# A change to a kernel

A Trainium2 kernel in raw Bass. Each change is traced through the code before it is run; then its result is given, and at the end why.

## The inputs

From the reference program:

~~~python
kernel_name = 'mk_dlrm_tower_d1_rec_r8_291c66'
~~~

The reference program's inputs, by name, type and shape:

~~~text
dense_ctx: float32 [512, 16]
ids: int32 [512, 39]
tbl_0: float32 [12500, 16]
tbl_1: float32 [12500, 16]
tbl_2: float32 [1000, 16]
tbl_3: float32 [1250, 16]
tbl_4: float32 [12500, 16]
tbl_5: float32 [125000, 16]
tbl_6: float32 [1000, 16]
tbl_7: float32 [1250, 16]
tbl_8: float32 [1250, 16]
tbl_9: float32 [1000, 16]
tbl_10: float32 [1250, 16]
tbl_11: float32 [1000, 16]
tbl_12: float32 [12500, 16]
tbl_13: float32 [12500, 16]
tbl_14: float32 [12500, 16]
tbl_15: float32 [1250, 16]
tbl_16: float32 [1000, 16]
tbl_17: float32 [12500, 16]
tbl_18: float32 [1000, 16]
tbl_19: float32 [125000, 16]
tbl_20: float32 [12500, 16]
tbl_21: float32 [1250, 16]
tbl_22: float32 [12500, 16]
tbl_23: float32 [125000, 16]
tbl_24: float32 [125000, 16]
tbl_25: float32 [1250, 16]
tbl_26: float32 [1000, 16]
tbl_27: float32 [1250, 16]
tbl_28: float32 [1000, 16]
tbl_29: float32 [1250, 16]
tbl_30: float32 [125000, 16]
tbl_31: float32 [1250, 16]
tbl_32: float32 [12500, 16]
tbl_33: float32 [125000, 16]
tbl_34: float32 [1000, 16]
tbl_35: float32 [1250, 16]
tbl_36: float32 [125000, 16]
tbl_37: float32 [12500, 16]
tbl_38: float32 [12500, 16]
W_top1: float32 [272, 512]
b_top1: float32 [512]
W_top2: float32 [512, 256]
b_top2: float32 [256]
W_top3: float32 [256, 1]
L0_rec_w0: float32 [39, 39, 128]
L0_rec_w1: float32 [39, 64, 128]
L0_rec_w2: float32 [39, 64, 128]
L0_rec_b0: float32 [128]
L0_rec_b1: float32 [128]
L0_rec_b2: float32 [128]
~~~

## The kernel

This version passes the check below. Lines that stand in the diff are not repeated here, as marked.

~~~python
from contextlib import ExitStack
import numpy as np
import concourse.bass as bass
from concourse import mybir
P = 128
B = 512
F = 39
D = 16
S = 128
HALF = S // 2
DENSE = 16
H1, H2 = 512, 256
CB = 32
N = CB * D
NCH = B // CB
QUAD = 32
FPT = P // QUAD
GAT = -(-F // FPT)
LAST = (F - FPT * (GAT - 1)) * QUAD
GBUF = 3
DELTAS = (F + 1) // 2
# ... lines 22 to 57 stand in the diff
    return (SPLIT_NUMBER[c, kind, g] - 1) % HRING
def shape_of(kind, g):
# ... lines 60 to 72 stand in the diff
        def psum(name, shape, dt=F32):
            return ctx.enter_context(nc.psum_tensor(name, shape, dt))
        def sem(name):
            return ctx.enter_context(nc.semaphore(name))
        ids_sb = sb("ids_sb", [P, NCH, GAT], I32)
        offsets_sb = sb("offsets_sb", [P, GAT], I32)
        index = sb("index", [P, NCH, GAT], I32)
        gat = sb("gat", [P, GBUF, GAT, D])
        x0_dram = nc.dram_tensor("x0_rows", [NCH, ROWS, N], F32, kind="Internal")
        x0base = sb("x0base", [R0, N])
# ... lines 83 to 95 stand in the diff
        r2 = sb("r2", [P, N])
        logit01 = sb("logit01", [P, B])
        logit2 = sb("logit2", [P, B])
        ctx_sb = sb("ctx_sb", [DENSE, B])
        wt1_sb = sb("wt1_sb", [P, 2, H1])
        wt1c_sb = sb("wt1c_sb", [DENSE, H1])
        bt1_sb = sb("bt1_sb", [P, H1 // P])
        wt2_sb = sb("wt2_sb", [P, H1 // P, H2])
        bt2_sb = sb("bt2_sb", [P, H2 // P])
        wt3_sb = sb("wt3_sb", [P, H2 // P])
        y_sb = sb("y_sb", [1, B])
        h1 = spread0[:, 0:H1 // P, :]
        h2 = spread0[:, H1 // P:H1 // P + H2 // P, :]
        base = psum("base", [P, N])
        x1 = psum("x1", [P, 2, N])
        x2 = psum("x2", [P, 2, N])
        z0 = psum("z0", [P, N])
        z1 = psum("z1", [P, N])
        z2 = psum("z2", [P, N])
        h1_sum = (z0, x1[:, 0, :], x1[:, 1, :], base)
        h2_sum = (z1, x2[:, 0, :])
        ids_in = sem("ids_in")
        index_ready = sem("index_ready")
        w0_in = sem("w0_in")
        w1_in = sem("w1_in")
        w2_in = sem("w2_in")
        bias_in = sem("bias_in")
        top_in = sem("top_in")
        gathered = [sem(f"gathered{b}") for b in range(GBUF)]
# ... lines 125 to 130 stand in the diff
        high_w_ready = sem("high_w_ready")
        low_w_ready = sem("low_w_ready")
# ... lines 133 to 138 stand in the diff
        r0_ready = sem("r0_ready")
        r1_ready = sem("r1_ready")
        r2_ready = sem("r2_ready")
        summed01 = sem("summed01")
        summed2 = sem("summed2")
        h1_done = sem("h1_done")
        h1_ready = sem("h1_ready")
        h2_done = sem("h2_done")
        h2_ready = sem("h2_ready")
        y_done = sem("y_done")
        y_ready = sem("y_ready")
        out_written = sem("out_written")
        block = ctx.enter_context(nc.Block())
        @block.sync
        def _(sp):
            def store_x0(c):
                sp.wait_ge(gathered[c % GBUF], 16 * GAT * (c // GBUF + 1))
                done = x0_stored[c % 2]
                first = x0_dram[c, 0:1, 0:1]
                full = GAT - 1
                sp.dma_start(bass.AP(first.tensor, first.offset, [[D, P], [FPT * N, full], [1, D]]),
                             gat[:, c % GBUF, 0:full, :]).then_inc(done, 16)
                tail = x0_dram[c, FPT * full:FPT * full + 1, 0:1]
                sp.dma_start(bass.AP(tail.tensor, tail.offset, [[D, LAST], [1, D]]),
                             gat[0:LAST, c % GBUF, full, :]).then_inc(done, 16)
                again = x0_dram[c, F:F + 1, 0:1]
                many = (ROWS - F) // FPT
                sp.dma_start(bass.AP(again.tensor, again.offset, [[D, P], [FPT * N, many], [1, D]]),
                             gat[:, c % GBUF, 0:many, :]).then_inc(done, 16)
            def load_base(c):
                sp.wait_ge(x0_stored[c % 2], 48 * (c // 2 + 1))
# ... lines 170 to 210 stand in the diff
            sp.dma_start(wt1c_sb[:, :], wt1[2 * P:, :]).then_inc(top_in, 16)
            sp.dma_start(bt1_sb[:, :], bt1).then_inc(top_in, 16)
            sp.dma_start(wt2_sb[:, :, :], wt2.rearrange("(t p) n -> p t n", p=P)).then_inc(top_in, 16)
            sp.dma_start(bt2_sb[:, :], bt2).then_inc(top_in, 16)
            sp.dma_start(wt3_sb[:, :], wt3).then_inc(top_in, 16)
            sp.dma_start(ctx_sb[:, :], ctxT).then_inc(top_in, 16)
# ... lines 217 to 223 stand in the diff
                    store_x0(i + 2)
            sp.wait_ge(y_ready, 1)
            sp.dma_start(out.rearrange("b o -> o b"), y_sb[:, :]).then_inc(out_written, 16)
            sp.wait_ge(out_written, 16)
        @block.gpsimd
        def _(pool):
            def gather(c, j):
                if j == 0 and c >= GBUF:
                    old = c - GBUF
                    pool.wait_ge(x0_stored[old % 2], 48 * (old // 2 + 1))
                rows = LAST if j == GAT - 1 else P
                pool.indirect_dma_start(
                    out=gat[0:rows, c % GBUF, j, :], out_offset=None, in_=table,
# ... lines 237 to 244 stand in the diff
                                   high[0:rows, h, 0:k, :].bitcast(F32), ALU.subtract).then_inc(pool_low, 1)
            pool.wait_ge(ids_in, 32)
            pool.tensor_tensor(index[:, :, :], ids_sb[:, :, :],
# ... lines 248 to 273 stand in the diff
            def take_high(c, kind, g):
# ... lines 275 to 292 stand in the diff
                    copies(x1, z0, 0, part, x1_ready)
                    return
                if c >= 1:
                    act.wait_ge(summed01, c)
                act.activation(r01[0:HALF, :], z0[HALF:S, :], ACT.Relu,
# ... lines 298 to 304 stand in the diff
                    copies(x2, z1, 1, part, x2_ready)
                    return
# ... lines 307 to 350 stand in the diff
                act.wait_ge(h1_done, m + 1)
                act.activation(h1[:, m, :], h1_sum[m][:, :], ACT.Relu,
                               bias=bt1_sb[:, m:m + 1]).then_inc(h1_ready, 1)
            for m in range(H2 // P):
                act.wait_ge(h2_done, m + 1)
                act.activation(h2[:, m, :], h2_sum[m][:, :], ACT.Relu,
                               bias=bt2_sb[:, m:m + 1]).then_inc(h2_ready, 1)
            act.wait_ge(y_done, 1)
            act.activation(y_sb[:, :], z0[0:1, :], ACT.Copy).then_inc(y_ready, 1)
        @block.vector
        def _(dve):
            def free_slot(c, kind, g):
                n = NUMBER[c, kind, g] - RING
# ... lines 364 to 377 stand in the diff
                                  base[0:rows, :].unsqueeze(1).to_broadcast([rows, k, N]),
                                  ALU.mult).then_inc(prod_done, 1)
# ... lines 380 to 386 stand in the diff
                free_slot(c, kind, g)
                rows, k = shape_of(kind, g)
                dve.tensor_tensor(prod[0:rows, slot(c, kind, g), :, :],
                                  spread[0:rows, c % 2, g, :].unsqueeze(1).to_broadcast([rows, k, N]),
                                  x[0:rows, :, :], ALU.mult).then_inc(prod_done, 1)
            def sum01(c):
                dve.wait_ge(r0_ready, c + 1)
                dve.wait_ge(r1_ready, c + 1)
                dve.tensor_reduce(logit01[:, c * CB:(c + 1) * CB], r01[:, :].rearrange("p (b d) -> p b d", d=D),
                                  AX.X, ALU.add).then_inc(summed01, 1)
            def sum2(c):
# ... lines 398 to 484 stand in the diff
            pe.wait_ge(summed2, NCH)
            for m in range(H1 // P):
                pe.matmul(h1_sum[m][:, :], wt1_sb[:, 1, m * P:(m + 1) * P], logit2[:, :],
                          start=False, stop=True).then_inc(h1_done, 1)
            for m in range(H2 // P):
                for k in range(H1 // P):
                    if m == 0:
                        pe.wait_ge(h1_ready, k + 1)
                    last = pe.matmul(h2_sum[m][:, :], wt2_sb[:, k, m * P:(m + 1) * P], h1[:, k, :],
                                     start=(k == 0), stop=(k == H1 // P - 1))
                last.then_inc(h2_done, 1)
            for k in range(H2 // P):
                pe.wait_ge(h2_ready, k + 1)
# ... lines 498 to 512 stand in the diff
    a = {k: np.asarray(v) for k, v in inputs.items()}
    fields = np.arange(F)
    h_of = np.tile(fields, (DELTAS, 1))
    k_of = np.stack([(fields + d) % F for d in range(DELTAS)])
    w0 = a["L0_rec_w0"]
    w0b = first_rows(w0, h_of, k_of).reshape(DPT, F, T0, S).copy()
    w0b[0, :, 0, :] = 0
    starts = np.cumsum([0] + [a[f"tbl_{f}"].shape[0] for f in range(F)])[:F]
    ids = np.zeros((NCH, CB, GAT * FPT), np.int32)
    ids[:, :, :F] = a["ids"].reshape(NCH, CB, F)
    offsets = np.zeros(GAT * FPT, np.int32)
    offsets[:F] = starts
    arrays = {
        "ids": ids.reshape(NCH, CB, GAT, FPT).transpose(3, 1, 0, 2).reshape(P, NCH * GAT),
        "offsets": np.repeat(offsets.reshape(GAT, FPT).T, QUAD, axis=0),
# ... lines 528 to 535 stand in the diff
        "wt2": a["W_top2"],
        "bt2": a["b_top2"].reshape(-1, P).T,
        "wt3": a["W_top3"].reshape(-1, P).T,
        "ctxT": a["dense_ctx"].T,
    }
    arrays = {f"{k}_dram": np.ascontiguousarray(v) for k, v in arrays.items()}
    nc = bacc.Bacc("TRN2", target_bir_lowering=False, num_devices=1)
# ... lines 543 to 549 stand in the diff
~~~

## The check

Each version is built for the chip and then run in the instruction-level simulator with its race detector on. The run must end, and the outputs must be finite and agree with the reference within bounds. A version can fail by a data race, a semaphore race, a deadlock, NaN or inf, wrong values, a read of memory that it has not written, or a refusal by the build. The simulator fills memory that was never written with NaN and refuses most reads of bytes that still belong to an earlier tile.

## Change 1, to the kernel above

~~~diff
--- before.py
+++ after.py
@@ -22,36 +22,61 @@
 DPT = P // F
 T0 = -(-DELTAS // DPT)
 R0 = DPT * F
-R0_LAST = (DELTAS - (T0 - 1) * DPT) * F
-ROWS = F + FPT * (-(-(DELTAS - 1) // FPT))
+R0_LAST = (DPT - (DPT * T0 - DELTAS)) * F
+ROWS = F + DELTAS - 1
 G0 = -(-T0 // 2)
 G1 = GAT
 RING = 8
-HRING = 3
-EARLY = 7
-PIECES = ((0, 3), (3, 7), (7, 10))
-SPLIT = {"L0": (1,), "L2": (0, 2, 4, 6, 8), "L1": (1, 3, 5, 7, 9)}
+HRING = 4
+EARLY = 6
+LAST_EARLY = 4
+RELU0_AFTER = (3, 3, 5)
+PIECES = ((0, 3), (3, 6), (6, 10))
+SPLIT = {"L0": (1,), "L2": (1, 2, 3, 5, 6, 8, 9), "L1": (1, 2, 4, 5, 7, 9)}
+ON_DVE = {("L2", 2): 3, ("L2", 3): 3, ("L2", 8): 4, ("L2", 9): 4}
+FIRST_GATHERS = {("L1", 1): 3, ("L1", 4): 3, ("L1", 7): 4}
+GATHERS_AFTER = {("L2", 1): 5, ("L2", 6): 5}
 ALU = mybir.AluOpType
 ACT = mybir.ActivationFunctionType
 AX = mybir.AxisListType
 F32 = mybir.dt.float32
 F32R = mybir.dt.float32r
 I32 = mybir.dt.int32
-def groups_of(i):
+def early_of(i):
+    return LAST_EARLY if i == NCH - 1 else EARLY
+def stages_of(i):
     out = []
+    early = early_of(i)
     if i < NCH:
-        out += [(i, "L0", g) for g in range(G0)]
+        out.append((i, "L0", range(G0)))
     if i >= 1:
-        out += [(i - 1, "L2", g) for g in range(EARLY)]
+        out.append((i - 1, "L2", range(early)))
     if i < NCH:
-        out += [(i, "L1", g) for g in range(G1)]
+        out.append((i, "L1", range(G1)))
     if i >= 1:
-        out += [(i - 1, "L2", g) for g in range(EARLY, G1)]
+        out.append((i - 1, "L2", range(early, G1)))
     return out
-ORDER = [x for i in range(NCH + 1) for x in groups_of(i)]
+def finish_order(kind, gs):
+    out = []
+    for g in gs:
+        if g not in SPLIT[kind]:
+            out.append(g)
+        if g - 1 in gs and g - 1 in SPLIT[kind]:
+            out.append(g - 1)
+    if gs[-1] in SPLIT[kind]:
+        out.append(gs[-1])
+    return out
+STAGES = [x for i in range(NCH + 1) for x in stages_of(i)]
+ORDER = [(c, kind, g) for c, kind, gs in STAGES for g in gs]
 NUMBER = {x: n + 1 for n, x in enumerate(ORDER)}
-SPLITS = [x for x in ORDER if x[2] in SPLIT[x[1]] and x not in groups_of(0)]
+DONE = {x: n + 1 for n, x in enumerate((c, kind, g) for c, kind, gs in STAGES for g in finish_order(kind, gs))}
+SPLITS = [x for x in ORDER if x[2] in SPLIT[x[1]]]
 SPLIT_NUMBER = {x: n + 1 for n, x in enumerate(SPLITS)}
+POOL_NUMBER = {x: n + 1 for n, x in enumerate(x for x in SPLITS if x[1:] not in ON_DVE)}
+DVE_NUMBER = {x: n + 1 for n, x in enumerate(x for x in SPLITS if x[1:] in ON_DVE)}
+LOWS_AFTER = {}
+for x in DVE_NUMBER:
+    LOWS_AFTER.setdefault(min(NUMBER[x] + ON_DVE[x[1:]], len(ORDER)), []).append(x)
 def slot(c, kind, g):
     return (NUMBER[c, kind, g] - 1) % RING
 def split_slot(c, kind, g):
@@ -60,13 +85,13 @@
     if kind == "L0":
         return (R0_LAST, 1) if g == G0 - 1 else (R0, 2)
     return (LAST, 2) if g == G1 - 1 else (P, 2)
-def tile_order(kind):
-    if kind == "L0":
-        return list(range(G0))
-    return list(SPLIT[kind]) + [g for g in range(G1) if g not in SPLIT[kind]]
-def place(kind, g):
-    return 2 * tile_order(kind).index(g)
-def tower_kernel(nc, ids, offsets, table, w0a, w0b, w1, w2, biases, wt1, bt1, wt2, bt2, wt3, ctxT, out):
+def whole(kind):
+    return [g for g in range(G1) if g not in SPLIT[kind]]
+def gathers_after(i, kind, g):
+    return FIRST_GATHERS.get((kind, g), 0) if i == 0 else GATHERS_AFTER.get((kind, g), 0)
+def stage_end(c, kind):
+    return max(DONE[c, kind, g] for g in range(G0 if kind == "L0" else G1))
+def tower_kernel(nc, ids, offsets, table, w0a, w0b, w1, w1_split, w2, w2_split, biases, wt1, bt1, wt2, bt2, wt3, ctxT, out):
     with ExitStack() as ctx:
         def sb(name, shape, dt=F32):
             return ctx.enter_context(nc.sbuf_tensor(name, shape, dt))
@@ -83,13 +108,16 @@
         spread0 = sb("spread0", [P, T0, N])
         spread = sb("spread", [P, 2, G1, N])
         w0_sb = sb("w0_sb", [R0, T0, S])
-        w0m_sb = sb("w0m_sb", [R0, T0, S])
-        w1_sb = sb("w1_sb", [P, 2 * G1, S])
-        w2_sb = sb("w2_sb", [P, 2 * G1, S])
+        w1_sb = sb("w1_sb", [P, 2 * len(whole("L1")), S])
+        w2_sb = sb("w2_sb", [P, 2 * len(whole("L2")), S])
         high_w = {k: sb(f"high_w_{k}", [P, 2 * len(SPLIT[k]), S], F32R) for k in SPLIT}
         low_w = {k: sb(f"low_w_{k}", [P, 2 * len(SPLIT[k]), S], F32R) for k in SPLIT}
+        n1, n2 = 2 * len(SPLIT["L1"]) * S // N, -(-2 * len(SPLIT["L2"]) * S // N)
+        w1_part = spread[:, 1, 0:n1, :].rearrange("p g n -> p (g n)")
+        w2_part = spread[:, 1, n1:n1 + n2, :].rearrange("p g n -> p (g n)")[:, 0:2 * len(SPLIT["L2"]) * S]
         bias_sb = sb("bias_sb", [S, 3])
         prod = sb("prod", [P, RING, 2, N])
+        w0_mirror = prod[0:R0, 0, :, :].rearrange("p k n -> p (k n)")[:, 0:T0 * S]
         high = sb("high", [P, HRING, 2, N], F32R)
         low = sb("low", [P, HRING, 2, N], F32R)
         r01 = sb("r01", [P, N])
@@ -125,6 +153,7 @@
         x0_stored = [sem(f"x0_stored{b}") for b in range(2)]
         base_in = sem("base_in")
         base_ready = sem("base_ready")
+        spread0_first = sem("spread0_first")
         spread0_in = sem("spread0_in")
         spread_in = [[sem(f"spread_in{p}_{b}") for b in range(2)] for p in range(len(PIECES))]
         w0_folded = sem("w0_folded")
@@ -133,6 +162,7 @@
         prod_done = sem("prod_done")
         high_ready = sem("high_ready")
         pool_low = sem("pool_low")
+        dve_low = sem("dve_low")
         mm_done = sem("mm_done")
         x1_ready = sem("x1_ready")
         x2_ready = sem("x2_ready")
@@ -170,41 +200,48 @@
                 if c >= 1:
                     sp.wait_ge(base_ready, c)
                 row = x0_dram[c, 0:1, 0:1]
-                sp.dma_start(x0base[:, :], bass.AP(row.tensor, row.offset, [[0, DPT], [N, F], [1, N]])
-                             ).then_inc(base_in, 16)
-            def load_spread0(c):
+                for j in range(DPT):
+                    sp.dma_start(x0base[j * F:(j + 1) * F, :], bass.AP(row.tensor, row.offset, [[N, F], [1, N]])
+                                 ).then_inc(base_in, 16)
+            def load_spread0(c, at, end, done):
                 if c >= 1:
                     sp.wait_ge(prod_done, NUMBER[c - 1, "L0", G0 - 1])
                 for j in range(DPT):
-                    many = len(range(j, DELTAS, DPT))
-                    row = x0_dram[c, j:j + 1, 0:1]
-                    src = bass.AP(row.tensor, row.offset, [[N, F], [DPT * N, many], [1, N]])
-                    sp.dma_start(spread0[j * F:(j + 1) * F, 0:many, :], src).then_inc(spread0_in, 16)
+                    many = min(end, DELTAS - j * T0) - at
+                    row = x0_dram[c, j * T0 + at:j * T0 + at + 1, 0:1]
+                    src = bass.AP(row.tensor, row.offset, [[N, F], [1, many * N]])
+                    sp.dma_start(spread0[j * F:(j + 1) * F, at:at + many, :].rearrange("p t n -> p (t n)"), src
+                                 ).then_inc(done, 16)
             def load_spread(c, p):
                 at, end = PIECES[p]
+                if c == 1 and p == 0:
+                    sp.wait_ge(low_w_ready, 3)
                 if c >= 2:
                     sp.wait_ge(prod_done, NUMBER[c - 2, "L2", end - 1])
-                for q in (0, 2, 1, 3):
-                    many = len(range(FPT * at + q, min(F, FPT * end), FPT))
-                    row = x0_dram[c, FPT * at + q:FPT * at + q + 1, 0:1]
-                    src = bass.AP(row.tensor, row.offset, [[0, QUAD], [FPT * N, many], [1, N]])
-                    sp.dma_start(spread[q * QUAD:(q + 1) * QUAD, c % 2, at:at + many, :], src
-                                 ).then_inc(spread_in[p][c % 2], 16)
+                for q in range(FPT):
+                    many = min(end, F - q * G1) - at
+                    row = x0_dram[c, q * G1 + at:q * G1 + at + 1, 0:1]
+                    src = bass.AP(row.tensor, row.offset, [[0, QUAD], [1, many * N]])
+                    sp.dma_start(spread[q * QUAD:(q + 1) * QUAD, c % 2, at:at + many, :].rearrange("p g n -> p (g n)"),
+                                 src).then_inc(spread_in[p][c % 2], 16)
             sp.dma_start(ids_sb[:, :, :], ids).then_inc(ids_in, 16)
             sp.dma_start(offsets_sb[:, :], offsets).then_inc(ids_in, 16)
             sp.dma_start(w0_sb[:, :, :], w0a).then_inc(w0_in, 16)
-            sp.dma_start(w0m_sb[:, :, :], w0b).then_inc(w0_in, 16)
+            sp.dma_start(w0_mirror, w0b).then_inc(w0_in, 16)
             sp.dma_start(bias_sb[:, :], biases).then_inc(bias_in, 16)
+            sp.dma_start(w1_part, w1_split).then_inc(w1_in, 16)
+            sp.dma_start(w2_part, w2_split).then_inc(w2_in, 16)
             sp.dma_start(w1_sb[:, :, :], w1).then_inc(w1_in, 16)
+            sp.dma_start(w2_sb[:, :, :], w2).then_inc(w2_in, 16)
             store_x0(0)
             load_base(0)
-            load_spread0(0)
+            load_spread0(0, 0, 2, spread0_first)
+            load_spread0(0, 2, T0, spread0_in)
             for p in range(len(PIECES)):
                 load_spread(0, p)
-            sp.dma_start(w2_sb[:, :, :], w2).then_inc(w2_in, 16)
             store_x0(1)
             load_base(1)
-            load_spread0(1)
+            load_spread0(1, 0, T0, spread0_in)
             for p in range(len(PIECES)):
                 load_spread(1, p)
             sp.dma_start(wt1_sb[:, :, :], wt1[0:2 * P, :].rearrange("(t p) n -> p t n", p=P)).then_inc(top_in, 16)
@@ -217,7 +254,7 @@
             store_x0(2)
             for i in range(1, NCH - 1):
                 load_base(i + 1)
-                load_spread0(i + 1)
+                load_spread0(i + 1, 0, T0, spread0_in)
                 for p in range(len(PIECES)):
                     load_spread(i + 1, p)
                 if i + 2 < NCH:
@@ -237,8 +274,7 @@
                     in_offset=bass.IndirectOffsetOnAxis(ap=index[0:rows, c, j:j + 1], axis=0),
                 ).then_inc(gathered[c % GBUF], 16)
             def take_low(c, kind, g):
-                n = SPLIT_NUMBER[c, kind, g]
-                pool.wait_ge(high_ready, n)
+                pool.wait_ge(high_ready, SPLIT_NUMBER[c, kind, g])
                 rows, k = shape_of(kind, g)
                 h = split_slot(c, kind, g)
                 pool.tensor_tensor(low[0:rows, h, 0:k, :], prod[0:rows, slot(c, kind, g), 0:k, :],
@@ -248,26 +284,26 @@
                                offsets_sb[:, :].unsqueeze(1).to_broadcast([P, NCH, GAT]), ALU.add
                                ).then_inc(index_ready, 1)
             pool.wait_ge(index_ready, 1)
-            for c in range(GBUF):
+            for c in range(2):
                 for j in range(GAT):
                     gather(c, j)
-            for i in range(1, NCH + 1):
+            for i in range(NCH + 1):
                 ahead = [(i + 2, j) for j in range(GAT)] if i + 2 < NCH else []
-                for x in groups_of(i):
-                    if x in SPLIT_NUMBER:
-                        take_low(*x)
-                        if ahead:
-                            gather(*ahead.pop(0))
+                for c, kind, gs in stages_of(i):
+                    for g in gs:
+                        if (c, kind, g) in POOL_NUMBER:
+                            take_low(c, kind, g)
+                        for _ in range(gathers_after(i, kind, g)):
+                            if ahead:
+                                gather(*ahead.pop(0))
                 assert not ahead
         @block.scalar
         def _(act):
-            def split_weights(kind, w):
-                n = 2 * len(SPLIT[kind])
-                at = place(kind, SPLIT[kind][0])
-                rows = R0 if kind == "L0" else P
-                act.activation(high_w[kind][0:rows, :, :], w[0:rows, at:at + n, :], ACT.Copy).then_inc(high_w_ready, 1)
+            def split_weights(kind, rows, w):
+                act.activation(high_w[kind][0:rows, :, :].rearrange("p t s -> p (t s)"), w, ACT.Copy
+                               ).then_inc(high_w_ready, 1)
             def take_base(c):
-                act.wait_ge(base_in, 16 * (c + 1))
+                act.wait_ge(base_in, 16 * DPT * (c + 1))
                 if c >= 1:
                     act.wait_ge(prod_done, NUMBER[c - 1, "L0", G0 - 1])
                 act.activation(base[0:R0, :], x0base[:, :], ACT.Copy).then_inc(base_ready, 1)
@@ -275,18 +311,21 @@
                 n = SPLIT_NUMBER[c, kind, g]
                 act.wait_ge(prod_done, NUMBER[c, kind, g])
                 if n > HRING:
-                    act.wait_ge(mm_done, NUMBER[SPLITS[n - 1 - HRING]])
+                    act.wait_ge(mm_done, DONE[SPLITS[n - 1 - HRING]])
                 rows, k = shape_of(kind, g)
                 act.activation(high[0:rows, split_slot(c, kind, g), 0:k, :],
                                prod[0:rows, slot(c, kind, g), 0:k, :], ACT.Copy).then_inc(high_ready, 1)
-            def copies(to, z, layer, kk, ready):
-                src = z[kk * QUAD:(kk + 1) * QUAD, :]
-                bias = bias_sb[kk * QUAD:(kk + 1) * QUAD, layer:layer + 1]
-                for q in range(FPT):
-                    act.activation(to[q * QUAD:(q + 1) * QUAD, kk, :], src, ACT.Relu, bias=bias).then_inc(ready, 1)
+            def copies(to, z, layer, tile, ready):
+                if tile == 0:
+                    parts = [(0, HALF, 0), (HALF, S, 0)]
+                else:
+                    parts = [(q * QUAD, (q + 1) * QUAD, (q + 1) % 2 * QUAD) for q in range(FPT)]
+                for at, end, k in parts:
+                    act.activation(to[at:end, tile, :], z[k:k + end - at, :], ACT.Relu,
+                                   bias=bias_sb[k:k + end - at, layer:layer + 1]).then_inc(ready, 1)
             def relu0(c, part):
                 if part == 0:
-                    act.wait_ge(mm_done, NUMBER[c, "L0", G0 - 1])
+                    act.wait_ge(mm_done, stage_end(c, "L0"))
                     if c >= 1:
                         act.wait_ge(prod_done, NUMBER[c - 1, "L1", G1 - 1])
                 if part < 2:
@@ -298,7 +337,7 @@
                                bias=bias_sb[HALF:S, 0:1]).then_inc(r0_ready, 1)
             def relu1(c, part):
                 if part == 0:
-                    act.wait_ge(mm_done, NUMBER[c, "L1", G1 - 1])
+                    act.wait_ge(mm_done, stage_end(c, "L1"))
                     if c >= 1:
                         act.wait_ge(prod_done, NUMBER[c - 1, "L2", G1 - 1])
                 if part < 2:
@@ -307,44 +346,39 @@
                 act.activation(r01[HALF:S, :], z1[HALF:S, :], ACT.Relu,
                                bias=bias_sb[HALF:S, 1:2]).then_inc(r1_ready, 1)
             def relu2(c):
-                act.wait_ge(mm_done, NUMBER[c, "L2", G1 - 1])
+                act.wait_ge(mm_done, stage_end(c, "L2"))
                 if c >= 1:
                     act.wait_ge(summed2, c)
                 act.activation(r2[:, :], z2[:, :], ACT.Relu, bias=bias_sb[:, 2:3]).then_inc(r2_ready, 1)
             act.wait_ge(w0_folded, 1)
-            split_weights("L0", w0_sb)
-            act.wait_ge(w1_in, 16)
-            split_weights("L1", w1_sb)
+            split_weights("L0", R0, w0_sb[:, 2 * SPLIT["L0"][0]:2 * SPLIT["L0"][0] + 2, :].rearrange("p t s -> p (t s)"))
+            act.wait_ge(w1_in, 32)
+            split_weights("L1", P, w1_part)
+            act.wait_ge(w2_in, 32)
+            split_weights("L2", P, w2_part)
+            act.wait_ge(bias_in, 16)
             take_base(0)
-            act.wait_ge(bias_in, 16)
-            for part in range(3):
-                relu0(0, part)
-            take_base(1)
-            act.wait_ge(w2_in, 16)
-            split_weights("L2", w2_sb)
-            for i in range(1, NCH + 1):
-                relu1(i - 1, 0)
-                if i < NCH:
-                    for g in SPLIT["L0"]:
-                        take_high(i, "L0", g)
-                relu1(i - 1, 1)
-                relu1(i - 1, 2)
-                if i >= 2:
-                    relu2(i - 2)
-                for g in range(EARLY):
-                    if g in SPLIT["L2"]:
-                        take_high(i - 1, "L2", g)
-                    if i < NCH and g in (2, 4, 6):
-                        relu0(i, g // 2 - 1)
-                if i < NCH:
-                    for g in range(G1):
-                        if g in SPLIT["L1"]:
-                            take_high(i, "L1", g)
-                        if g == 2 and i + 1 < NCH:
+            for i in range(NCH + 1):
+                if i >= 1:
+                    for part in range(3):
+                        relu1(i - 1, part)
+                if i == NCH:
+                    relu2(NCH - 2)
+                for c, kind, gs in stages_of(i):
+                    for g in gs:
+                        if (c, kind, g) in SPLIT_NUMBER:
+                            take_high(c, kind, g)
+                        if kind == "L0" and g == G0 - 1 and i >= 2:
+                            relu2(i - 2)
+                        if kind == "L2" and i < NCH:
+                            for part in range(3):
+                                if g == RELU0_AFTER[part]:
+                                    relu0(i, part)
+                        if kind == "L1" and g == 3 and i + 1 < NCH:
                             take_base(i + 1)
-                for g in range(EARLY, G1):
-                    if g in SPLIT["L2"]:
-                        take_high(i - 1, "L2", g)
+                    if kind == "L0" and i == 0:
+                        for part in range(3):
+                            relu0(i, part)
             relu2(NCH - 1)
             act.wait_ge(top_in, 16 * 7)
             for m in range(H1 // P):
@@ -364,14 +398,21 @@
                 if n < 1:
                     return
                 old = ORDER[n - 1]
-                if old in SPLIT_NUMBER:
-                    dve.wait_ge(pool_low, SPLIT_NUMBER[old])
+                if old in DVE_NUMBER:
+                    return
+                if old in POOL_NUMBER:
+                    dve.wait_ge(pool_low, POOL_NUMBER[old])
                 else:
-                    dve.wait_ge(mm_done, NUMBER[old])
+                    dve.wait_ge(mm_done, DONE[old])
             def product0(c, g):
                 if g == 0:
                     dve.wait_ge(base_ready, c + 1)
-                    dve.wait_ge(spread0_in, 16 * DPT * (c + 1))
+                    if c == 0:
+                        dve.wait_ge(spread0_first, 16 * DPT)
+                    else:
+                        dve.wait_ge(spread0_in, 16 * DPT * (c + 1))
+                if c == 0 and g == 1:
+                    dve.wait_ge(spread0_in, 16 * DPT)
                 free_slot(c, "L0", g)
                 rows, k = shape_of("L0", g)
                 dve.tensor_tensor(prod[0:rows, slot(c, "L0", g), 0:k, :], spread0[0:rows, 2 * g:2 * g + k, :],
@@ -380,7 +421,7 @@
             def product(c, kind, g):
                 x, ready = (x1, x1_ready) if kind == "L1" else (x2, x2_ready)
                 if g == 0:
-                    dve.wait_ge(ready, 2 * FPT * (c + 1))
+                    dve.wait_ge(ready, (2 + FPT) * (c + 1))
                 for p, (at, _) in enumerate(PIECES):
                     if g == at and kind == "L1":
                         dve.wait_ge(spread_in[p][c % 2], 16 * FPT * (c // 2 + 1))
@@ -398,87 +439,96 @@
                 dve.wait_ge(r2_ready, c + 1)
                 dve.tensor_reduce(logit2[:, c * CB:(c + 1) * CB], r2[:, :].rearrange("p (b d) -> p b d", d=D),
                                   AX.X, ALU.add).then_inc(summed2, 1)
-            def split_weights(kind, w, done):
+            def take_low(c, kind, g):
+                dve.wait_ge(high_ready, SPLIT_NUMBER[c, kind, g])
+                rows, k = shape_of(kind, g)
+                h = split_slot(c, kind, g)
+                dve.tensor_tensor(low[0:rows, h, 0:k, :], prod[0:rows, slot(c, kind, g), 0:k, :],
+                                  high[0:rows, h, 0:k, :].bitcast(F32), ALU.subtract).then_inc(dve_low, 1)
+            def split_weights(kind, rows, w, done):
                 dve.wait_ge(high_w_ready, done)
-                n = 2 * len(SPLIT[kind])
-                at = place(kind, SPLIT[kind][0])
-                rows = R0 if kind == "L0" else P
-                dve.tensor_tensor(low_w[kind][0:rows, :, :], w[0:rows, at:at + n, :],
-                                  high_w[kind][0:rows, :, :].bitcast(F32), ALU.subtract).then_inc(low_w_ready, 1)
+                dve.tensor_tensor(low_w[kind][0:rows, :, :].rearrange("p t s -> p (t s)"), w,
+                                  high_w[kind][0:rows, :, :].rearrange("p t s -> p (t s)").bitcast(F32),
+                                  ALU.subtract).then_inc(low_w_ready, 1)
             dve.wait_ge(w0_in, 32)
-            dve.tensor_tensor(w0_sb[:, :, :], w0_sb[:, :, :], w0m_sb[:, :, :], ALU.add).then_inc(w0_folded, 1)
-            split_weights("L0", w0_sb, 1)
+            w0_all = w0_sb[:, :, :].rearrange("p t s -> p (t s)")
+            dve.tensor_tensor(w0_all, w0_all, w0_mirror, ALU.add).then_inc(w0_folded, 1)
+            split_weights("L0", R0, w0_sb[:, 2 * SPLIT["L0"][0]:2 * SPLIT["L0"][0] + 2, :].rearrange("p t s -> p (t s)"), 1)
+            split_weights("L1", P, w1_part, 2)
+            split_weights("L2", P, w2_part, 3)
             for i in range(NCH + 1):
-                if i < NCH:
-                    for g in range(G0):
-                        product0(i, g)
-                if i == 0:
-                    split_weights("L1", w1_sb, 2)
-                if i >= 1:
-                    for g in range(EARLY):
-                        product(i - 1, "L2", g)
-                        if g == 1:
-                            sum01(i - 1)
-                        if g == 3 and i >= 2:
-                            sum2(i - 2)
-                if i < NCH:
-                    for g in range(G1):
-                        product(i, "L1", g)
-                if i == 0:
-                    split_weights("L2", w2_sb, 3)
-                if i >= 1:
-                    for g in range(EARLY, G1):
-                        product(i - 1, "L2", g)
+                for c, kind, gs in stages_of(i):
+                    for g in gs:
+                        if kind == "L0":
+                            product0(c, g)
+                        else:
+                            product(c, kind, g)
+                        for x in LOWS_AFTER.get(NUMBER[c, kind, g], ()):
+                            take_low(*x)
+                        if kind == "L2" and g == 1:
+                            sum01(c)
+                        if kind == "L2" and g == 3 and c >= 1:
+                            sum2(c - 1)
             sum2(NCH - 1)
         @block.tensor
         def _(pe):
-            def sum_group(c, kind, g):
+            def sum_whole(c, kind, g, closes):
                 z, w = {"L0": (z0, w0_sb), "L1": (z1, w1_sb), "L2": (z2, w2_sb)}[kind]
-                if g == 0 and c >= 1:
+                at = 2 * g if kind == "L0" else 2 * whole(kind).index(g)
+                rows, k = shape_of(kind, g)
+                pe.wait_ge(prod_done, NUMBER[c, kind, g])
+                for j in range(k):
+                    last = pe.matmul(z[:, :], w[0:rows, at + j, :], prod[0:rows, slot(c, kind, g), j, :],
+                                     start=g == 0 and j == 0, stop=closes and j == k - 1)
+                last.then_inc(mm_done, 1)
+            def sum_high(c, kind, g):
+                z = {"L0": z0, "L1": z1, "L2": z2}[kind]
+                at = 2 * SPLIT[kind].index(g)
+                rows, k = shape_of(kind, g)
+                h = split_slot(c, kind, g)
+                pe.wait_ge(high_ready, SPLIT_NUMBER[c, kind, g])
+                for j in range(k):
+                    for v in (high_w, low_w):
+                        pe.matmul(z[:, :], v[kind][0:rows, at + j, :], high[0:rows, h, j, :],
+                                  start=g == 0 and j == 0 and v is high_w, stop=False)
+            def sum_low(c, kind, g, closes):
+                z = {"L0": z0, "L1": z1, "L2": z2}[kind]
+                at = 2 * SPLIT[kind].index(g)
+                rows, k = shape_of(kind, g)
+                h = split_slot(c, kind, g)
+                if (c, kind, g) in POOL_NUMBER:
+                    pe.wait_ge(pool_low, POOL_NUMBER[c, kind, g])
+                else:
+                    pe.wait_ge(dve_low, DVE_NUMBER[c, kind, g])
+                for j in range(k):
+                    last = pe.matmul(z[:, :], high_w[kind][0:rows, at + j, :], low[0:rows, h, j, :],
+                                     start=False, stop=closes and j == k - 1)
+                last.then_inc(mm_done, 1)
+            def sum_stage(c, kind, gs):
+                closing = stage_end(c, kind)
+                if gs[0] == 0 and c >= 1:
                     pe.wait_ge({"L0": r0_ready, "L1": r1_ready, "L2": r2_ready}[kind], c)
-                rows, k = shape_of(kind, g)
-                opens, closes = g == 0, g == (G0 if kind == "L0" else G1) - 1
-                if (c, kind, g) not in SPLIT_NUMBER:
-                    pe.wait_ge(prod_done, NUMBER[c, kind, g])
-                    for j in range(k):
-                        last = pe.matmul(z[:, :], w[0:rows, place(kind, g) + j, :],
-                                         prod[0:rows, slot(c, kind, g), j, :],
-                                         start=opens and j == 0, stop=closes and j == k - 1)
-                else:
-                    n, h = SPLIT_NUMBER[c, kind, g], split_slot(c, kind, g)
-                    at = 2 * SPLIT[kind].index(g)
-                    pe.wait_ge(high_ready, n)
-                    for j in range(k):
-                        for v in (high_w, low_w):
-                            pe.matmul(z[:, :], v[kind][0:rows, at + j, :], high[0:rows, h, j, :],
-                                      start=opens and j == 0 and v is high_w, stop=False)
-                    pe.wait_ge(pool_low, n)
-                    for j in range(k):
-                        last = pe.matmul(z[:, :], high_w[kind][0:rows, at + j, :], low[0:rows, h, j, :],
-                                         start=False, stop=closes and j == k - 1)
-                last.then_inc(mm_done, 1)
-            pe.wait_ge(w0_folded, 1)
-            for g in range(G0):
-                sum_group(0, "L0", g)
-            pe.wait_ge(w1_in, 16)
-            for g in range(G1):
-                sum_group(0, "L1", g)
+                for g in gs:
+                    if g in SPLIT[kind]:
+                        sum_high(c, kind, g)
+                    else:
+                        sum_whole(c, kind, g, DONE[c, kind, g] == closing)
+                    if g - 1 in gs and g - 1 in SPLIT[kind]:
+                        sum_low(c, kind, g - 1, DONE[c, kind, g - 1] == closing)
+                if gs[-1] in SPLIT[kind]:
+                    sum_low(c, kind, gs[-1], DONE[c, kind, gs[-1]] == closing)
+            pe.wait_ge(w1_in, 32)
+            pe.wait_ge(w2_in, 32)
             pe.wait_ge(low_w_ready, 3)
-            for i in range(1, NCH):
-                for g in range(G0):
-                    sum_group(i, "L0", g)
-                for g in range(EARLY):
-                    sum_group(i - 1, "L2", g)
-                for g in range(G1):
-                    sum_group(i, "L1", g)
-                for g in range(EARLY, G1):
-                    sum_group(i - 1, "L2", g)
+            for i in range(NCH):
+                for c, kind, gs in stages_of(i):
+                    sum_stage(c, kind, gs)
             pe.wait_ge(top_in, 16 * 7)
             pe.wait_ge(r0_ready, NCH)
             for m in range(H1 // P):
                 pe.matmul(h1_sum[m][:, :], wt1c_sb[:, m * P:(m + 1) * P], ctx_sb[:, :], start=True, stop=False)
-            for g in range(G1):
-                sum_group(NCH - 1, "L2", g)
+            for c, kind, gs in stages_of(NCH):
+                sum_stage(c, kind, gs)
             pe.wait_ge(summed01, NCH)
             for m in range(H1 // P):
                 pe.matmul(h1_sum[m][:, :], wt1_sb[:, 0, m * P:(m + 1) * P], logit01[:, :], start=False, stop=False)
@@ -498,15 +548,16 @@
                 last = pe.matmul(z0[0:1, :], wt3_sb[:, k:k + 1], h2[:, k, :],
                                  start=(k == 0), stop=(k == H2 // P - 1))
             last.then_inc(y_done, 1)
-def layer_rows(w, kind):
-    full = np.zeros((GAT * FPT, 2 * QUAD, S), w.dtype)
-    full[:F] = w
-    tiles = full.reshape(GAT, FPT, 2, QUAD, S).transpose(1, 3, 0, 2, 4)
-    return tiles[:, :, tile_order(kind)].reshape(P, 2 * GAT * S)
+def layer_rows(w, gs):
+    full = np.zeros((FPT * G1, 2, QUAD, S), w.dtype)
+    full[:F] = w.reshape(F, 2, QUAD, S)
+    full = full.reshape(FPT, G1, 2, QUAD, S)
+    rows = np.stack([np.stack([full[q, :, (q + tile) % 2] for q in range(FPT)]) for tile in range(2)])
+    return rows.transpose(1, 3, 2, 0, 4)[:, :, list(gs)].reshape(P, 2 * len(gs) * S)
 def first_rows(w, second, first):
     full = np.zeros((T0 * DPT, F, S), w.dtype)
     full[:DELTAS] = w[first, second]
-    return full.reshape(T0, DPT * F, S).transpose(1, 0, 2).reshape(R0, T0 * S)
+    return full.reshape(DPT, T0, F, S).transpose(0, 2, 1, 3).reshape(R0, T0 * S)
 def kernel(**inputs):
     import concourse.bacc as bacc
     from concourse.bass_utils import run_bass_kernel_spmd
@@ -528,8 +579,10 @@
         "table": np.concatenate([a[f"tbl_{f}"] for f in range(F)], axis=0),
         "w0a": first_rows(w0, k_of, h_of),
         "w0b": w0b.reshape(R0, T0 * S),
-        "w1": layer_rows(a["L0_rec_w1"], "L1"),
-        "w2": layer_rows(a["L0_rec_w2"], "L2"),
+        "w1": layer_rows(a["L0_rec_w1"], whole("L1")),
+        "w1_split": layer_rows(a["L0_rec_w1"], SPLIT["L1"]),
+        "w2": layer_rows(a["L0_rec_w2"], whole("L2")),
+        "w2_split": layer_rows(a["L0_rec_w2"], SPLIT["L2"]),
         "biases": np.stack([a["L0_rec_b0"], a["L0_rec_b1"], a["L0_rec_b2"]], axis=1),
         "wt1": a["W_top1"],
         "bt1": a["b_top1"].reshape(-1, P).T,
@@ -543,7 +596,8 @@
     ap = {k: nc.dram_tensor(k, v.shape, mybir.dt.from_np(v.dtype), kind="ExternalInput").ap()
           for k, v in arrays.items()}
     out = nc.dram_tensor("out_dram", (B, 1), F32, kind="ExternalOutput").ap()
-    tower_kernel(nc, *[ap[f"{k}_dram"] for k in ("ids", "offsets", "table", "w0a", "w0b", "w1", "w2", "biases",
+    tower_kernel(nc, *[ap[f"{k}_dram"] for k in ("ids", "offsets", "table", "w0a", "w0b", "w1", "w1_split", "w2",
+                                                 "w2_split", "biases",
                                                  "wt1", "bt1", "wt2", "bt2", "wt3", "ctxT")], out)
     r = run_bass_kernel_spmd(nc, [arrays], core_ids=[0])
     return r.results[0]["out_dram"]
~~~

### Trace

1. The diff, in order.
- Constants: `R0_LAST` and `ROWS` rewritten; `HRING` 3 to 4; new `EARLY`, `PIECES`, `SPLIT`; stage, finish and counting tables (`DONE`, `POOL_NUMBER`, `DVE_NUMBER`, `LOWS_AFTER`).
- Buffers: `w0m_sb` removed; `w0_mirror` is a view of `prod` slot 0; `w1_part` and `w2_part` are views of `spread[:, 1]`; `w1_sb`, `w2_sb` hold whole tiles only.
- Semaphores: `spread0_first`, `dve_low` added.
- SP: `load_base` uses three DMAs; `load_spread0` and `load_spread` read contiguous runs of `x0_dram` rows; load order changes.
- Pool: two chunks gathered up front, the rest interleaved.
- ACT: weight splits, `copies` and the loop rewritten.
- DVE: some `take_low` calls move here; `product0` waits in two parts.
- PE: `sum_high` and `sum_low` are separated by one group.
- Host: `layer_rows`, `first_rows` repacked; two new inputs.

2. Constants. DPT = 128//39 = 3, DELTAS = 20, T0 = 7, R0 = 117. New `R0_LAST` is (3 - (21 - 20)) * 39 = 78, the same as the old (20 - 18) * 39. Old `ROWS` was 39 + 4 * 5 = 59; new `ROWS` is 39 + 19 = 58. Who else uses `ROWS`? The `x0_dram` shape and `store_x0`. The latter is followed in step 7.

3. Reused memory. `w0_mirror` needs 7 * 128 = 896 elements of a 1024-element slot, on 117 partitions. The DVE fold reads it and increments `w0_folded`; ACT raises `high_w_ready` only after that, and DVE waits for it in `split_weights` before any product writes `prod`. That wait closes the reuse.
`w1_part` takes 12 * 128 = 1536 elements, so n1 = 3; `w2_part` takes 14 * 128 = 1792, so n2 = 4 groups. Both fit in groups 0..6 of `spread[:, 1]`. Could `load_spread(1, p)` overwrite them early? `if c == 1 and p == 0: sp.wait_ge(low_w_ready, 3)` stands on SP before pieces 0, 1 and 2 are issued, and the third low split follows every high split through `high_w_ready`. Closed.

4. Counting and deadlock. At i = 0 Pool meets L1 groups 1, 4, 7 with 3 + 3 + 4 = 10 gathers, emptying `ahead` for chunk 2. At i = 1 L2 groups 1 and 6 give 5 + 5. At i = 14 and 15 `ahead` is empty. The assert holds.
`copies` makes 2 increments for tile 0 and 4 for tile 1, and DVE waits for `(2 + FPT) * (c + 1)` = 6 per chunk. `base_in` gets 48 per chunk, matching `16 * DPT`.
For i = 15 the early L2 part ends at g = 3, which is split and on DVE with a delay of 3. PE's trailing `sum_low` waits for `dve_low` after DVE's L1 g = 2 product. That product needs relu0 parts 0 and 1, which need only `stage_end(15, "L0")`, already summed by PE. Its ring predecessor is eight numbers back, in L0. No cycle appears.

5. Slots. `free_slot` returns at once for an old group in `DVE_NUMBER`: its low pass ran at NUMBER + 3 or + 4, under RING = 8, on the same engine, and had waited for ACT's `high_ready`. PE reads `high` and `low`, not `prod`, for that group. `high` is reused after `DONE[SPLITS[n - 1 - HRING]]` on `mm_done`, the completion count after `sum_low`. Closed.

6. Operands. Tile 0 of `copies` writes partitions 0..63 and 64..127 from z[0:64]; tile 1 writes quadrants from quadrant (q + 1) % 2. Host `layer_rows` uses half (q + tile) % 2: for tile 1 this is 1, 0, 1, 0, matching. `load_spread` with q = 3, at = 6 gives many = min(10, 39 - 30) - 6 = 3, rows 36..38, which are stored. Group 9 has no fourth quadrant and uses LAST = 96 partitions. Closed.

7. `load_spread0` against the writers of `x0_dram`. The only stores are the three in `store_x0`, outside every diff hunk. The first writes fields 0..35, the second 36..38. The third is `many = (ROWS - F) // FPT` with `[[D, P], [FPT * N, many], [1, D]]`. Does 58 still give enough? Previously (59 - 39)//4 = 5, rows 39..58. Now (58 - 39)//4 = 4, so rows 39..54. Rows 55, 56 and 57 of every chunk are allocated but receive no store.
Are they read? For `load_spread0(0, 2, T0, spread0_in)` and j = 2: many = min(7, 20 - 14) - 2 = 4, starting row 2 * 7 + 2 = 16. The source `[[N, F], [1, many * N]]` runs h = 0..38 and four consecutive rows, so h = 38 reads rows 54..57. The read stays inside 58 rows, so it is not out of bounds, but 55..57 were never written.
For j = 1 the maximum is 9 + 38 + 4 = 51. For `spread0_first`, j = 2 reaches 14 + 38 + 1 = 53. Only that later piece is hit.

8. Do those bytes matter? With d = 17 (t = 3) and h = 38, partition 2 * 39 + 38 = 116 of `spread0` holds row 55. `product0(0, 1)` multiplies t = 2 and 3 over `rows = R0` = 117 partitions, so it takes partition 116. Rows 56 and 57 enter through t = 4 and t = 5 at g = 2. L0 g = 1 is split: ACT copies the product to `high`, and PE contracts over all 117 partitions into `z0`. A zero weight would not hide it, and d = 17 carries a real weight anyway.
The wait `x0_stored >= 48` is met by three complete DMAs, so nothing stalls or races there; the rows simply stay as the simulator filled them, with NaN.

9. Weighing. No wait, slot or new view in the traced code gives an earlier fault. The unwritten rows are met on every schedule, in chunk 0. The forecast is failure by NaN: the fill value of rows 55..57 is carried by the spread load into the L0 products and through `z0` to the output. The cause is a never-written read, so G is the neighbouring letter. The stated refusal covers bytes of an earlier tile, whereas these never-written rows of `x0_dram` likely show themselves as NaN; E is therefore the likelier report.

Verdict before the run: it produces NaN or inf (chance of passing: 4 in 100).

### Result

The version produced NaN or inf.

~~~text
NonfiniteError: x0_rows has 3072 nan elements, 3.8461538461538463%
~~~

## Trying a fix

Step 7 found it: the j = 2 load from row 16 reads 39 * 4 * 512 = 79872 elements of `x0_rows`. Rows 55, 56 and 57 occur in it 3, 2 and 1 times: 6 * 512 = 3072 NaN, or 3.846 percent. The rewritten `ROWS` caused it.

~~~diff
--- before.py
+++ after.py
@@ -24,5 +24,5 @@
 R0 = DPT * F
 R0_LAST = (DPT - (DPT * T0 - DELTAS)) * F
-ROWS = F + DELTAS - 1
+ROWS = F + FPT * (-(-(DELTAS - 1) // FPT))
 G0 = -(-T0 // 2)
 G1 = GAT
~~~

`ROWS` becomes 59, so `many` is 5 and the third store covers rows 39 to 58, all inside the tensor and taken from gathered groups 0 to 4. Every row up to 57 is then written. There are still three stores, so the counts of 48 hold; row 58 is simply unread. The remaining risk is a second fault in the large rewrite that the early NaN hid, such as a race or a wrong weight order. Chance of passing: 88 in 100.

The patched version failed with a data race.

~~~text
RaceCondition: Single-core race (core 0)
WRITE(prod) without proper synchronization with prior op READ(prod) which is DVE instruction #30, but this WRITE is only synchronized with DVE instructions through #27.
Prior Instruction I-2484 : DVE TensorTensor wait:S[high_ready]>=10 out=[dt.float32r@low_set+1024:[[4096, 128], [1, 1024]]] in=[dt.float32@prod_set+4096:[[8192, 128], [1, 1024]], dt.float32@high_set+1024:[[4096, 128], [1, 1024]]] op=AluOpType.subtract  update:S[dve_low]++1
Current Instruction I-2498 : DVE TensorTensor out=[dt.float32@prod_set+4096:[[8192, 128], [1, 1024]]] in=[dt.float32@spread_set+7168:[[10240, 128], [0, 2], [1, 512]], dt.float32@x1_set:[[1024, 128], [1, 1024]]] op=AluOpType.mult  update:S[prod_done]++1
~~~

### A second try, on top of the first

The NaN is gone; a race it hid now shows. The prior read is `take_low` on DVE for L2 g = 2 of chunk 0: split 10 (`high_ready` >= 10), number 21, `prod` slot 4, offset 4096. The overwriting product is number 29, L1 g = 4 of chunk 1. `free_slot` finds the old group in `DVE_NUMBER` and takes the added bare `return`, so DVE program order alone separates read and write; the message calls the write synchronized only through instruction 27, before the read's 30. Step 5 wrongly took "on the same engine" as closing this. The repair must wait for the read's completion. `dve_low` already counts it, and `DVE_NUMBER` follows the order of these passes, so that wait in `free_slot` mends all such groups.

~~~diff
--- before.py
+++ after.py
@@ -400,6 +400,6 @@
                 old = ORDER[n - 1]
                 if old in DVE_NUMBER:
-                    return
-                if old in POOL_NUMBER:
+                    dve.wait_ge(dve_low, DVE_NUMBER[old])
+                elif old in POOL_NUMBER:
                     dve.wait_ge(pool_low, POOL_NUMBER[old])
                 else:
~~~

Each slot whose old group was subtracted on DVE now waits for that subtraction to complete. The awaited increment is issued 3 or 4 numbers after the group, before reuse 8 later, so DVE cannot block on itself. The passes run in `DVE_NUMBER` order, so the count names the right one. ACT's read of the slot is covered through `high_ready`. The risk left is another hidden fault later in the chunks or in the packed weights. Chance of passing: 87 in 100.

The patched version passed the check.

The pass confirms both mendings together in the simulator; the patched version was not run on a chip. Both cure: the repeat store now covers the rows that are loaded, and `free_slot` waits for the subtraction that reads the slot. Given up are the exact `ROWS` of the change (row 58 is stored but not loaded) and the early return. The wait was not tested without the first mending.

## Why change 1 failed

The first rule comes from the code: every row of `x0_dram` that a load reads must first be stored. `store_x0` fills the repeated rows in blocks of `FPT` by a floor division. Before the change `ROWS` was rounded up by the same block, so the division left no remainder.

The second rule is the one that the race detector held the kernel to: a write over a slot must be ordered by a wait, directly or through another engine, or by an explicit drain, after the completion of the earlier reads, even when read and write are both on DVE. Before the change `free_slot` had such a wait for every old group, `pool_low` for the split ones and `mm_done` for the rest. Moving some subtractions to DVE brought in a third case without one.

For the first fault a chip would be harmed too, though not run: those rows should repeat fields 16 to 18, and whatever the DRAM held would be multiplied by real weights. For the second fault no run shows harm on a chip: products 25 to 28 stand on DVE's queue between that read and the write of number 29.

The trace in hindsight. Step 7 decided it; its row numbers recount correctly. Its "Only that later piece is hit" holds for chunk 0; `load_spread0(1, 0, T0, spread0_in)` and the loads of the later chunks reach row 57 as well.

Step 9 is false in "carried by the spread load into the L0 products and through `z0` to the output": the message names `x0_rows`, and its 79872 elements are the load's source, so the run stopped there.

Step 5 closes the early return in `free_slot` on "on the same engine" order. The second run shows that as a data race, which the NaN had hidden. Step 4 is inexact in "which need only `stage_end(15, "L0")`": `relu0` also waits on `prod_done` for the last L1 product of chunk 14. That product stands earlier on DVE, so the finding of no cycle is not upset, and it is borne out for the patched version, which ran to its end.

To carry over. When a buffer's row count is changed from a rounded size to an exact one, recompute every floor division that derives a store's count from it, and compare the last stored row with the last row each load reads. When a reader moves to the engine that overwrites its slot, keep a wait, direct or through another engine, that orders the write after the read's completion.
